# Two-layer network with cross-attention, gated expert mixtures and latent attention

A Trainium2 kernel in raw Bass, and a series of changes to it. Each change is traced through the code, then its result is given.

The kernel holds 16 tiles of 128 rows in SBUF and runs stage after stage, each stage giving each engine it uses its own program, with semaphores ordering the engines. Most matrix operands are kept as a bf16 high half and a bf16 remainder, and the three passes in `PASSES` add their products in PSUM. `norm_stage` can prefetch weights: the sync engine loads them while the scalar engine makes high halves and gpsimd makes remainders. In `cross_stage` a group is two tiles and eight steps; the tensor engine interleaves scores, transposes and value products of one group with side units from `PROJ` that prepare the next group. The scalar engine copies out high halves and takes exponentials, the vector engine makes remainders, maxima and the normalised output, and counts such as `s_low` and `s_ex` free the shared PSUM banks.

## The inputs

The reference program's inputs, by name, type and shape:

~~~text
x: float32 [16, 128, 256]
ctx_2048: float32 [16, 128, 512]
mask_BxS2_if0: int32 [16, 128]
g_xattn: float32 [2]
g_ffn: float32 [2]
L0_xattn_W_in: float32 [256, 256]
L0_xattn_b_in: float32 [256]
L0_xattn_g_res: float32 [256]
L0_xattn_g_init: float32 [512]
L0_ffn_Wg: float32 [256, 8]
L0_ffn_bg: float32 [8]
L0_ffn_W0: float32 [8, 256, 1024]
L0_ffn_b0: float32 [8, 1024]
L0_ffn_W1: float32 [8, 256, 1024]
L0_ffn_b1: float32 [8, 1024]
L0_ffn_W2: float32 [8, 1024, 256]
L0_ffn_b2: float32 [8, 256]
L1_xattn_Wq: float32 [256, 1024]
L1_xattn_Wkv: float32 [512, 2048]
L1_xattn_null_kv: float32 [2, 64]
L1_xattn_Wout: float32 [1024, 256]
L1_xattn_ln_scale: float32 [256]
L1_xattn_ln_bias: float32 [256]
L1_ffn_q_w: float32 [256, 256]
L1_ffn_q_b: float32 [256]
L1_ffn_k_w: float32 [256, 128]
L1_ffn_k_b: float32 [128]
L1_ffn_v_w: float32 [256, 128]
L1_ffn_v_b: float32 [128]
L1_ffn_o_w: float32 [256, 256]
L1_ffn_o_b: float32 [256]
L1_ffn_router_w: float32 [256, 8]
L1_ffn_router_b: float32 [8]
L1_ffn_w1: float32 [8, 256, 512]
L1_ffn_b1: float32 [8, 512]
L1_ffn_w2: float32 [8, 512, 256]
L1_ffn_b2: float32 [8, 256]
~~~

## The kernel

This version passes the check below. Parts that the changes do not touch are left out, as marked.

~~~python
import math
from contextlib import ExitStack
import concourse.bass as bass
from concourse import mybir
F32 = mybir.dt.float32
BF16 = mybir.dt.bfloat16
I32 = mybir.dt.int32
ACT = mybir.ActivationFunctionType
ALU = mybir.AluOpType
AX = mybir.AxisListType
P = 128
NT = 16
T = NT * P
D = 256
KD = D // P
CTX = 512
KC = CTX // P
E = 8
PASSES = ((0, 0), (0, 1), (1, 0))
LN_EPS = 1e-5
RMS_EPS = 1e-5
DECAY_EPS = 0.001
DECAY_DT = -math.log(-math.expm1(-DECAY_EPS))
XHEADS, XDH = 16, 64
LHEADS, LDH = 16, 8
XW = P + 1
def ts(start, size):
    return bass.ds(start, size)
AHEAD = 1
def start_ahead(sp, *sems):
    for sem in sems:
        sp.sem_inc(sem, AHEAD)
def wait_past_zero(eng, sem, value):
    if not isinstance(value, int) or value > 0:
        eng.wait_ge(sem, value)
class Chain:
    def __init__(self, eng, sem):
        self.eng, self.sem, self.n = eng, sem, 0
# ... lines 39 to 42 left out
class Scope(ExitStack):
# ... lines 44 to 47 left out
    def sb(self, name, shape, dt=F32):
        return self.enter_context(self.nc.sbuf_tensor(f"{self.stage}_{name}", shape, dt))
    def sem(self, name):
        self.sems.append(self.nc.alloc_semaphore(f"{self.stage}_{name}"))
        return self.sems[-1]
# ... lines 53 to 56 left out
    def block(self):
        return self.enter_context(self.nc.Block())
class Shared:
    def __init__(self, nc, scope):
        self.ps = scope.enter_context(nc.psum_tensor("banks", [P, 8, 512], F32))
# ... lines 62 to 68 left out
def tile_stats(eng, src, raw, done):
    for b in range(NT):
        eng.bn_stats(raw[:, b, :], src[:, b, :]).then_inc(done, 1)
# ... lines 72 to 81 left out
def depool_stage(nc, S, A):
    with Scope(nc, "dp") as c:
# ... lines 84 to 126 left out
        CONSTS = 7
        @block.sync
        def _(sp):
            start_ahead(sp, s_act, s_out, s_ztc, s_zt)
            sp.dma_start(lens[:, 0, :], A["mask_BxS2_if0"]).then_inc(s_len, 16)
            for q in range(4):
                sp.dma_start(S.x[:, 4 * q:4 * q + 4, :],
                             A["x"][4 * q:4 * q + 4].rearrange("b p d -> p b d")).then_inc(s_x, 16)
            sp.dma_start(win[:, :, :], A["L0_xattn_W_in"].rearrange("(c p) d -> p c d", p=P)).then_inc(s_win, 16)
            for q in range(4):
                sp.dma_start(ctx[:, 4 * q:4 * q + 4, :],
                             A["ctx_2048"][4 * q:4 * q + 4].rearrange("b p d -> p b d")).then_inc(s_ctx, 16)
# ... lines 139 to 160 left out
        def _(act):
# ... lines 162 to 182 left out
            with act.Fori(0, NT // 2) as i:
                for j in range(2):
                    b = 2 * i + j
                    act.wait_ge(s_zt, b + 1 + AHEAD)
                    act.wait_ge(s_out, b + AHEAD)
                    act.activation(zT[:, j, :], ps[:, j, 0:D], ACT.Copy).then_inc(s_ztc, 1)
        @block.tensor
        def _(pe):
# ... lines 191 to 229 left out
        def _(dve):
# ... lines 231 to 269 left out
            chain.link(dve.tensor_scalar(diff[:, :, :], diff[:, :, :], float(P - 1), part[:, :], ALU.min, ALU.subtract))
            dve.tensor_scalar(decay[:, :, :], diff[:, :, :], 0.0, None, ALU.max).then_inc(s_diff, 1)
            dve.wait_ge(s_root, 2)
            chain.link(dve.reciprocal(S.rstd[:, :], S.rstd[:, :]))
# ... lines 274 to 287 left out
            with dve.Fori(0, NT // 2) as i:
                for j in range(2):
                    b = 2 * i + j
                    dve.wait_ge(s_zt, b + AHEAD)
                    dve.tensor_scalar(z[:, j, :], S.x[:, ts(b, 1), :].squeeze(1), S.mean[:, ts(b, 1)],
                                      S.rstd[:, ts(b, 1)], ALU.subtract, ALU.mult).then_inc(s_z, 1)
                    dve.wait_ge(s_out, b + AHEAD)
                    dve.scalar_tensor_tensor(out=cg[:, j, :], in0=ctx[:, ts(b, 1), 0:D].squeeze(1),
# ... lines 296 to 300 left out
def norm_stage(nc, S, stage, prefetch=None, residual=None):
    UNITS, DEEP, LAG = NT // 2, 4, 2
    with Scope(nc, stage) as c:
# ... lines 304 to 310 left out
        def bank(u):
            return ps[:, u % DEEP, :].rearrange("p (t k s) -> p k t s", t=2, k=KD)
        def part(u, a):
            return S.zt[:, a, :, 2 * u * P:(2 * u + 2) * P].rearrange("p k (t s) -> p k t s", t=2)
        if prefetch:
            @block.sync
            def _(sp):
                prefetch.load_first(sp)
            @block.gpsimd
            def _(pool):
                prefetch.split_first(pool)
        @block.scalar
        def _(act):
            act.wait_ge(s_var, 1)
            act.activation(S.rstd[:, :], S.rstd[:, :], ACT.Sqrt).then_inc(s_root, 1)
            for u in range(UNITS):
                act.wait_ge(s_tr, u + 1)
                act.activation(part(u, 0), bank(u), ACT.Copy).then_inc(s_hi, 1)
                if prefetch and u < prefetch.firsts:
                    prefetch.high_first(act, u)
        @block.tensor
        def _(pe):
            for u in range(UNITS):
                pe.wait_ge(s_z, 2 * u + 2)
                if u >= DEEP:
                    pe.wait_ge(s_lo, u - DEEP + 1)
                for t in range(2):
                    for k in range(KD):
                        mm = pe.transpose(ps[:, u % DEEP, (t * KD + k) * P:(t * KD + k + 1) * P],
                                          z[:, u % DEEP, t, k * P:k * P + P], S.ident[:, :])
                mm.then_inc(s_tr, 1)
        @block.vector
        def _(dve):
# ... lines 344 to 350 left out
            for u in range(UNITS + LAG):
                if u < UNITS:
                    for t in range(2):
                        b = 2 * u + t
                        dve.tensor_scalar(z[:, u % DEEP, t, :], S.x[:, b, :], S.mean[:, b:b + 1], S.rstd[:, b:b + 1],
                                          ALU.subtract, ALU.mult).then_inc(s_z, 1)
                if u >= LAG:
                    dve.wait_ge(s_hi, u - LAG + 1)
                    dve.tensor_tensor(part(u - LAG, 1), bank(u - LAG), part(u - LAG, 0), ALU.subtract).then_inc(s_lo, 1)
                if residual is not None and u < UNITS:
                    dve.wait_ge(s_z, 2 * u + 2)
# ... lines 362 to 365 left out
def gate_stage(nc, S, stage, A, wg, bg, b2, gate, top_of_probs, factor=1.0, prefetch=None):
    with Scope(nc, stage) as c:
# ... lines 368 to 388 left out
        BANKS = 4
        @block.sync
        def _(sp):
            sp.dma_start(wraw[:, :, :], wg.rearrange("(k p) e -> p k e", p=P)).then_inc(s_w, 16)
            sp.dma_start(brow[:, :], bg.partition_broadcast(P)).then_inc(s_w, 16)
            for t in range(NT):
                sp.dma_start(b2rep[E * t:E * t + E, :], b2).then_inc(s_b2, 16)
        @block.gpsimd
        def _(pool):
            chain = Chain(pool, s_pool)
            chain.link(pool.memset(ones[:, :], 1.0))
            chain.link(pool.affine_select(out=own[:, :], in_=ones[:, :], compare_op=ALU.is_ge, fill=0.0,
                                          base=0, pattern=[[-E, NT]], channel_multiplier=1))
            chain.link(pool.affine_select(out=own[:, :], in_=own[:, :], compare_op=ALU.is_ge, fill=0.0,
                                          base=E - 1, pattern=[[E, NT]], channel_multiplier=-1))
            chain.link(pool.memset(earlier[:, :, :], 1.0))
            chain.link(pool.affine_select(out=earlier[:, :, :], in_=earlier[:, :, :], compare_op=ALU.is_ge, fill=0.0,
                                          base=-1, pattern=[[1, E], [-1, E]], channel_multiplier=0))
            pool.wait_ge(s_b2, 16 * NT)
            for u in range(NT // 2):
                pool.tensor_tensor(rhs[:, 2 * u:2 * u + 2, :], b2rep[:, :].unsqueeze(1).broadcast_to([P, 2, D]),
                                   own[:, 2 * u:2 * u + 2].unsqueeze(2).broadcast_to([P, 2, D]), ALU.mult).then_inc(s_rhs, 1)
        @block.scalar
        def _(act):
            act.wait_ge(s_sub, 1)
            act.activation(pr[:, :, :], pr[:, :, :], ACT.Exp).then_inc(s_exp, 1)
        @block.tensor
        def _(pe):
            pe.wait_ge(s_split, 2)
            for b in range(NT):
                n = 0
                for wp, ap in PASSES:
                    for k in range(KD):
                        mm = pe.matmul(ps[:, 7, b * E:b * E + E], S.zt[:, ap, k, b * P:b * P + P], w[:, wp, k, :],
                                       start=(n == 0), stop=(n == 3 * KD - 1))
                        n += 1
            mm.then_inc(s_lg, 1)
            pe.wait_ge(s_cw, 1)
            pe.transpose(ps[:, 6, 0:P], S.cw[:, :, :].rearrange("p t e -> p (t e)"), S.ident[:, :]).then_inc(s_cwT, 1)
            pe.wait_ge(s_cwTs, 1)
            for u in range(NT // 2):
                pe.wait_ge(s_rhs, u + 1)
                if u >= BANKS:
                    pe.wait_ge(s_res, u - BANKS + 1)
                pe.matmul(ps[:, u % BANKS, :], cwT[:, :], rhs[:, 2 * u:2 * u + 2, :].rearrange("p t d -> p (t d)"),
                          start=True, stop=True).then_inc(s_bias, 1)
        @block.vector
        def _(dve):
            chain = Chain(dve, s_dve)
            dve.wait_ge(s_w, 32)
            dve.tensor_copy(w[:, 0, :, :], wraw[:, :, :]).then_inc(s_split, 1)
            dve.wait_ge(s_split, 1)
            dve.tensor_tensor(w[:, 1, :, :], wraw[:, :, :], w[:, 0, :, :], ALU.subtract).then_inc(s_split, 1)
            dve.wait_ge(s_lg, 1)
            chain.link(dve.tensor_tensor(lg[:, :, :], ps[:, 7, 0:NT * E].rearrange("p (t e) -> p t e", e=E),
                                         brow[:, :].unsqueeze(1).broadcast_to([P, NT, E]), ALU.add))
            chain.link(dve.tensor_reduce(top[:, :], lg[:, :, :], AX.X, ALU.max))
            dve.tensor_tensor(pr[:, :, :], lg[:, :, :], top[:, :].unsqueeze(2).broadcast_to([P, NT, E]),
                              ALU.subtract).then_inc(s_sub, 1)
            dve.wait_ge(s_exp, 1)
            dve.wait_ge(s_pool, 5)
            def share(values):
                chain.link(dve.tensor_reduce(top[:, :], values, AX.X, ALU.add))
# ... lines 452 to 485 left out
class Ring:
    def __init__(self, nc, scope, mats):
        self.mats = mats
        self.n = len(mats)
        self.raw, self.split = [], []
        for i, m in enumerate(mats):
            rows, cols = m.shape[1], m.shape[2]
            self.raw.append(scope.sb(f"raw{i}", [P, rows // P, cols]))
            self.split.append([scope.sb(f"w{i}_{j}", [P, 2, rows // P, cols], BF16) for j in range(2)])
        self.s_turn = scope.sem("wturn")
        self.s_raw, self.s_split, self.s_free = scope.sem("wraw"), scope.sem("wsplit"), scope.sem("wfree")
        self.s_high, self.firsts = scope.sem("whigh"), self.n
    def load(self, sp, e, wait=True):
        if wait:
            sp.wait_ge(self.s_split, 2 * self.n * e)
        for raw, m in zip(self.raw, self.mats):
            src = m[e] if isinstance(e, int) else m[ts(e, 1)].squeeze(0)
            sp.dma_start(raw[:, :, :], src.rearrange("(k p) h -> p k h", p=P)).then_inc(self.s_raw, 16)
    def halves(self, pool, e, j, wait=True):
        pool.wait_ge(self.s_raw, 16 * self.n * (e + 1))
        if wait:
            pool.wait_ge(self.s_free, e - 1)
            pool.sem_inc(self.s_turn)
        for i in range(self.n):
            hi, lo = self.split[i][j][:, 0, :, :], self.split[i][j][:, 1, :, :]
            pool.tensor_copy(hi, self.raw[i][:, :, :]).then_inc(self.s_split, 1)
            pool.wait_ge(self.s_split, 2 * self.n * e + 2 * i + 1)
            pool.tensor_tensor(lo, self.raw[i][:, :, :], hi, ALU.subtract).then_inc(self.s_split, 1)
    def load_first(self, sp):
        self.load(sp, 0, wait=False)
    def high_first(self, act, i):
        act.wait_ge(self.s_raw, 16 * self.n)
        act.activation(self.split[i][0][:, 0, :, :], self.raw[i][:, :, :], ACT.Copy).then_inc(self.s_high, 1)
    def split_first(self, pool):
        for i in range(self.n):
            pool.wait_ge(self.s_high, i + 1)
            pool.tensor_tensor(self.split[i][0][:, 1, :, :], self.raw[i][:, :, :], self.split[i][0][:, 0, :, :],
                               ALU.subtract).then_inc(self.s_split, 2)
def expert_stage(nc, S, stage, ring, up_bias, gate_bias, hid):
    M = hid // P
    NB, BT = 4, 4
    W = BT * P
    LAG = 2
    HB = 4
    gated = up_bias is not None
    with Scope(nc, stage) as c:
        nb = 2 if gated else 1
# ... lines 533 to 542 left out
        GB, UB, YB = (0, 1), (2, 3), (4, 5)
        PRIMED = 2
        LOWS = AHEAD if gated else PRIMED
# ... lines 546 to 556 left out
        def _(sp):
            start_ahead(sp, s_y)
            if gated:
                start_ahead(sp, s_lo)
            sp.dma_start(brow[:, 0, :], gate_bias.rearrange("e (m p) -> (e m) p", p=P)).then_inc(s_b, 16)
            if gated:
                sp.dma_start(brow[:, 1, :], up_bias.rearrange("e (m p) -> (e m) p", p=P)).then_inc(s_b, 16)
            with sp.Fori(1, E) as e:
                ring.load(sp, e)
        @block.gpsimd
        def _(pool):
            ring.halves(pool, 1, 1, wait=False)
            with pool.Fori(1, E // 2) as pair:
                for j in range(2):
                    ring.halves(pool, 2 * pair + j, j)
        @block.scalar
        def _(act):
            act.wait_ge(s_bT, 1)
            act.activation(bcol[:, :, :], ps[:, 7, 0:nb * E * M].rearrange("p (b m) -> p b m", b=nb), ACT.Copy).then_inc(s_bcol, 1)
            act.wait_ge(s_bcol, 1)
            for j in range(PRIMED):
                act.activation(prime[:, 0, j:j + 1], bcol[:, 0, 0:1], ACT.Copy).then_inc(s_act, 1)
            def body(e, j, tb, first):
                for m in range(M):
                    s = (e * NB + tb) * M + m
                    act.wait_ge(s_gate, s + 1)
                    act.sem_inc(s_turn)
                    act.activation(acted[:, m % 2, :], ps[:, GB[m % 2], :], ACT.Silu if gated else ACT.Gelu,
                                   bias=bcol[:, 0, ts(e * M + m, 1)]).then_inc(s_act, 1)
            over_blocks(act, body, lambda e, j: None)
        @block.tensor
        def _(pe):
# ... lines 589 to 622 left out
            def body(e, j, tb, first):
                if first:
                    pe.wait_ge(ring.s_split, 2 * ring.n * (e + 1))
                for m in range(M):
                    up(e, j, tb, m)
# ... lines 628 to 638 left out
        def _(dve):
            dve.wait_ge(s_bcol, 1)
            for j in range(PRIMED):
                dve.tensor_copy(prime[:, 1, j:j + 1], bcol[:, 0, 0:1]).then_inc(s_prod if gated else s_lo, 1)
            def hidden(e, tb, m):
                s = (e * NB + tb) * M + m
# ... lines 645 to 656 left out
                dve.tensor_tensor(hg[:, m % HB, 1, :], prod[:, m % 2, :], hg[:, m % HB, 0, :],
                                  ALU.subtract).then_inc(s_lo, 1)
            def collect(e, tb):
                dve.wait_ge(s_down, (e * NB + tb + 1) * M)
# ... lines 661 to 673 left out
class CrossWeights:
    CHUNK = 2048
    SLOTS = 2
    def __init__(self, nc, scope, wq, wkv, wout):
        inner = wq.shape[1]
        self.q = scope.sb("wq", [P, 2, KD, inner], BF16)
        self.kv = scope.sb("wkv", [P, 2, KC, 2 * inner], BF16)
        self.out = scope.sb("wout", [P, 2, inner // P, D], BF16)
        self.raw = scope.sb("xraw", [P, self.SLOTS, self.CHUNK])
        self.s_raw = [scope.sem(f"xraw{i}") for i in range(self.SLOTS)]
        self.s_split = scope.sem("xsplit")
        self.parts = [(wq.rearrange("(k p) h -> p k h", p=P), lambda a: self.q[:, a, :, :])]
        self.parts += [(wkv[k * P:(k + 1) * P, :].unsqueeze(1), lambda a, k=k: self.kv[:, a, k:k + 1, :]) for k in range(KC)]
        self.parts += [(wout.rearrange("(m p) d -> p m d", p=P), lambda a: self.out[:, a, :, :])]
        self.n = self.firsts = len(self.parts)
        self.s_high = scope.sem("xhigh")
    def slot(self, i, like):
        return self.raw[:, i % self.SLOTS, :].rearrange("p (k h) -> p k h", k=like.shape[1])
    def load_first(self, sp):
        for i, (src, _) in enumerate(self.parts):
            if i >= self.SLOTS:
                sp.wait_ge(self.s_split, i - self.SLOTS + 1)
            sp.dma_start(self.slot(i, src), src).then_inc(self.s_raw[i % self.SLOTS], 16)
    def high_first(self, act, i):
        src, dst = self.parts[i]
        act.wait_ge(self.s_raw[i % self.SLOTS], 16 * (i // self.SLOTS + 1))
        act.activation(dst(0), self.slot(i, src), ACT.Copy).then_inc(self.s_high, 1)
    def split_first(self, pool):
        for i, (src, dst) in enumerate(self.parts):
            pool.wait_ge(self.s_high, i + 1)
            pool.tensor_tensor(dst(1), self.slot(i, src), dst(0), ALU.subtract).then_inc(self.s_split, 1)
def cross_stage(nc, S, A, cross):
    GB = 2
    NG = NT // GB
    W = GB * P
    INNER = XHEADS * XDH
    MI = INNER // P
    UNITS = XHEADS // 4
    STEPS = GB * UNITS
    SCALE = XDH ** -0.5
    with Scope(nc, "xa") as c:
# ... lines 715 to 739 left out
        s_cin = [c.sem(f"cin{i}") for i in range(2)]
        (s_rows, s_nkb, s_xb, s_side, s_high, s_low, s_sc, s_max, s_mx, s_ex, s_t, s_th, s_tl, s_pv, s_dn, s_pn,
         s_pnv, s_osum, s_o, s_rs, s_dve, s_stats, s_var, s_root, s_t1, s_lns, s_res) = (
            c.sem(n) for n in ("rows", "nkb", "xb", "side", "high", "low", "sc", "max", "mx", "ex", "t", "th", "tl",
                               "pv", "dn", "pn", "pnv", "osum", "o", "rs", "dve", "stats", "var", "root", "t1",
                               "lns", "res"))
        ps = S.ps
        SCB, TRB, SIDEB, PVB = (0, 1), (2, 3), (4, 5), 6
        block = c.block()
        PROJ = [("q", 0), ("ctx", 0), ("q", 1), ("ctx", 1), ("q", 2), ("k", 0), ("q", 3), ("k", 1), ("k", 2), ("k", 3),
                ("null", 0), ("v", 0), ("v", 1), ("null", 1), ("v", 2), ("v", 3)]
        ENDS = {1: ("ot", 0), 2: ("ot", 1), 3: ("out", 0)}
        def ending(s):
            return [ENDS[s % UNITS] + (s // UNITS - 1,)] if s % UNITS in ENDS else []
        def side(g, s):
            units = PROJ[2 * s:2 * s + 2] + ending(s)
            if isinstance(g, int):
                units = [u for u in units if (g < NG - 1 if len(u) == 2 else 2 * g + u[2] >= 0)]
            return units
        FULL = [u for s in range(STEPS) for u in PROJ[2 * s:2 * s + 2] + ending(s)]
        LAST_END = [ENDS[s] + (-1,) for s in (1, 2, 3)]
        ORDER = ([(-1, u) for u in PROJ] + [(g, u) for g in range(NG) for s in range(STEPS) for u in side(g, s)]
                 + [(NG, u) for u in LAST_END])
        any_kind = lambda u: True
        has_parts = lambda u: u[0] not in ("null", "out")
        def number(g, u, kind=any_kind):
            of_kind = [x for x in ORDER if kind(x[1])]
            if isinstance(g, int):
                return of_kind.index((g, u))
            return of_kind.index((1, u)) + len([x for x in FULL if kind(x)]) * (g - 1)
        def bank(g, u):
            assert len(FULL) % 2 == 0
            return ps[:, SIDEB[number(g if isinstance(g, int) else 1, u) % 2], :]
# ... lines 773 to 783 left out
        def over_groups(eng, before, body):
            for u in PROJ:
                before(u)
            body(0, 0, 0)
            with eng.Fori(0, NG // 2 - 1) as i:
                body(2 * i + 1, 1, i)
                body(2 * i + 2, 0, i + 1)
            body(NG - 1, 1, NG // 2 - 1)
        def unit(g, j, s):
            return g + s // STEPS, (j + s // STEPS) % 2, s % STEPS
        def exists(g, s):
            return not isinstance(g, int) or 0 <= g * STEPS + s < NG * STEPS
        @block.sync
        def _(sp):
            null = A["L1_xattn_null_kv"]
            for g in range(NG):
                if g >= 2:
                    sp.wait_ge(s_side, number(g - 3, ("ctx", 1)) + 1)
                sp.dma_start(cin[:, g % 2, :, :], A["ctx_2048"][GB * g:GB * g + GB].rearrange("b p d -> p b d")
                             ).then_inc(s_cin[g % 2], 16)
                if g == 0:
                    for h in range(2):
                        sp.dma_start(nk[h * XDH:(h + 1) * XDH, 0:1], null[0].rearrange("(p a) -> p a", a=1)).then_inc(s_rows, 16)
                    sp.dma_start(nv[:, :], null[1].partition_broadcast(P)).then_inc(s_rows, 16)
                    sp.dma_start(lns[:, :], A["L1_xattn_ln_scale"].partition_broadcast(P)).then_inc(s_rows, 16)
                    sp.dma_start(lnb[:, :], A["L1_xattn_ln_bias"].partition_broadcast(P)).then_inc(s_rows, 16)
        @block.gpsimd
        def _(pool):
            pool.wait_ge(s_lns, 2)
            pool.tensor_tensor(S.x[:, :, :], S.x[:, :, :], lnb[:, :].unsqueeze(1).broadcast_to([P, NT, D]),
                               ALU.add).then_inc(s_xb, 1)
            def null_values(b, e):
                pool.wait_ge(s_pn, b + 1)
                wait_past_zero(pool, s_osum, b)
                pool.tensor_tensor(pnv[:, :, :], pn[:, e, :].unsqueeze(2).broadcast_to([P, XHEADS, XDH]),
                                   nv[:, :].unsqueeze(1).broadcast_to([P, XHEADS, XDH]), ALU.mult).then_inc(s_pnv, 1)
            null_values(0, 0)
            with pool.Fori(0, NT // 2 - 1) as i:
                null_values(2 * i + 1, 1)
                null_values(2 * i + 2, 0)
            null_values(NT - 1, 1)
        @block.scalar
        def _(act):
            def high(g, u, j):
                if not has_parts(u):
                    return
                dst, k = destination(u, j, 0)
                act.wait_ge(s_side, number(g, u) + 1)
                act.activation(dst, bank(g, u).rearrange("p (k s) -> p k s", k=k), ACT.Copy).then_inc(s_high, 1)
            def exps(g, j, s):
                e, u = s // UNITS, s % UNITS
                n = g * STEPS + s
                act.wait_ge(s_mx, g * (STEPS // 2) + s // 2 + 1)
                wait_past_zero(act, s_t, n - 3)
                for i in range(4):
                    h = 4 * u + i
                    ex = act.activation(pexp[:, (u // 2) % 2, h % 8, :], ps[:, SCB[h % 2], (h % 8) // 2 * P:((h % 8) // 2 + 1) * P],
                                        ACT.Exp, bias=nmx[:, e, h:h + 1], scale=SCALE, accum_out=sums[:, e, h:h + 1])
                ex.then_inc(s_ex, 1)
                if u == UNITS - 1:
                    act.wait_ge(s_dn, g * GB + e + 1)
                    act.activation(pn[:, e, :], dn[:, e, :], ACT.Exp).then_inc(s_pn, 1)
            def turned(g, s):
                act.wait_ge(s_t, g * STEPS + s + 1)
                act.activation(pt[:, s % 2, 0, :], ps[:, TRB[s % 2], :], ACT.Copy).then_inc(s_th, 1)
            def before(u):
                high(-1, u, 0)
                if u == PROJ[-1]:
                    exps(0, 0, 0)
                    exps(0, 0, 1)
# ... lines 854 to 869 left out
        def _(pe):
            def side_unit(g, u, j, half):
                kind, i = u[:2]
                wait_past_zero(pe, s_low, number(g, u) - 1)
                out = bank(g, u)
                if kind == "ctx":
# ... lines 876 to 879 left out
                elif kind in ("k", "q"):
                    if u == ("k", 0):
                        pe.wait_ge(s_low, number(g, ("ctx", 1)) + 1)
                    w, ks = (cross.kv, KC) if kind == "k" else (cross.q, KD)
                    for m in (2 * i, 2 * i + 1):
# ... lines 885 to 898 left out
                elif kind == "null":
                    pe.wait_ge(s_low, number(g, ("q", 3)) + 1)
                    for m in range(MI):
                        for n, (wp, ap) in enumerate(PASSES):
                            mm = pe.matmul(out[:, 2 * m:2 * m + 2], qt[:, j, ap, m, i * P:i * P + P], nkb[:, wp, :],
                                           start=(n == 0), stop=(n == 2))
                elif kind == "ot":
                    pe.wait_ge(s_o, GB * g + u[2] + 1)
                    flat = o[:, :, :].rearrange("p h d -> p (h d)")
                    for k in range(4):
                        mm = pe.transpose(out[:, k * P:k * P + P], flat[:, (4 * i + k) * P:(4 * i + k + 1) * P], S.ident[:, :])
                else:
                    pe.wait_ge(s_low, number(g, ("ot", 1, u[2])) + 1)
                    n = 0
                    for m in range(MI):
                        for wp, ap in PASSES:
                            mm = pe.matmul(out[:, 0:D], ot[:, ap, m, :], cross.out[:, wp, m, :],
                                           start=(n == 0), stop=(n == 3 * MI - 1))
                            n += 1
                mm.then_inc(s_side, 1)
            def scores(g, j, s):
                e, u = s // UNITS, s % UNITS
                wait_past_zero(pe, s_ex, g * STEPS + s)
                pe.wait_ge(s_low, number(g - 1, ("k", 1 if s == 0 else 3)) + 1)
                for m in range(2 * u, 2 * u + 4):
                    for n, (wp, ap) in enumerate(PASSES):
                        for p in range(2):
                            rows, at = slice(p * XDH, (p + 1) * XDH), (m % 4) * P
                            mm = pe.matmul(ps[:, SCB[p], at:at + P], qt[rows, j, ap, m, e * P:e * P + P],
                                           kt[rows, j, wp, m, e * P:e * P + P], start=(n == 0), stop=(n == 2))
                mm.then_inc(s_sc, 1)
            def turn(g, s):
                wait_past_zero(pe, s_tl, g * STEPS + s - 1)
                pe.wait_ge(s_ex, g * STEPS + s + 1)
                for i in range(4):
                    mm = pe.transpose(ps[:, TRB[s % 2], i * P:i * P + P], pexp[:, (s // 2) % 2, 4 * (s % 2) + i, :], S.ident[:, :])
                mm.then_inc(s_t, 1)
            def values(g, j, s):
                e, u = s // UNITS, s % UNITS
                pe.wait_ge(s_tl, g * STEPS + s + 1)
                if u == 0:
                    wait_past_zero(pe, s_osum, g * GB + e)
                    pe.wait_ge(s_low, number(g - 1, ("v", 2 * e + 1)) + 1)
                for i in range(4):
                    h = 4 * u + i
                    for n, (wp, ap) in enumerate(PASSES):
                        mm = pe.matmul(ps[:, PVB + h // 8, (h % 8) * XDH:(h % 8 + 1) * XDH], pt[:, u % 2, ap, i * P:(i + 1) * P],
                                       v[:, j, wp, e, h * XDH:(h + 1) * XDH], start=(n == 0), stop=(n == 2))
                mm.then_inc(s_pv, 1)
            def before(u):
                if u == ("null", 0):
                    pe.wait_ge(s_nkb, 1)
                side_unit(-1, u, 0, 0)
                if u == PROJ[-1]:
                    scores(0, 0, 0)
            def body(g, j, half):
                for s in range(STEPS):
                    if s % 2 == 0 and exists(g, s + 2):
                        scores(*unit(g, j, s + 2))
                    turn(g, s)
# ... lines 959 to 970 left out
        def _(dve):
# ... lines 972 to 981 left out
            def low(g, u, j):
                kind, i = u[:2]
                if has_parts(u):
                    dst, k = destination(u, j, 1)
                    dve.wait_ge(s_high, number(g, u, has_parts) + 1)
                    dve.tensor_tensor(dst, bank(g, u).rearrange("p (k s) -> p k s", k=k), destination(u, j, 0)[0],
                                      ALU.subtract).then_inc(s_low, 1)
                    return
                dve.wait_ge(s_side, number(g, u) + 1)
                if kind == "null":
                    dve.tensor_scalar(nnull[:, j, i, :], bank(g, u)[:, 0:XHEADS], -SCALE, None, ALU.mult).then_inc(s_low, 1)
                else:
                    tile = ts(GB * g + u[2], 1)
                    dve.tensor_copy(o2[:, tile, :].squeeze(1), bank(g, u)[:, 0:D]).then_inc(s_low, 1)
                    dve.wait_ge(s_low, number(g, u) + 1)
                    dve.bn_stats(raw[:, tile, :].squeeze(1), o2[:, tile, :].squeeze(1)).then_inc(s_stats, 1)
            def maxima(g, j, s):
                e, u = s // UNITS, s % UNITS
                n = g * (STEPS // 2) + s // 2
                dve.wait_ge(s_sc, n + 1)
                for p in range(2):
                    dve.tensor_reduce(mx[:, e, 4 * u + p:4 * u + 8:2], ps[:, SCB[p], :].rearrange("p (h k) -> p h k", h=4),
                                      AX.X, ALU.max).then_inc(s_max, 1)
                hs = slice(4 * u, 4 * u + 8)
                dve.wait_ge(s_max, 2 * n + 2)
                dve.scalar_tensor_tensor(out=nmx[:, e, hs], in0=mx[:, e, hs], scalar=-SCALE, in1=nnull[:, j, e, hs],
                                         op0=ALU.mult, op1=ALU.min).then_inc(s_mx, 1)
                if u == UNITS - 2:
                    dve.wait_ge(s_mx, n + 1)
                    dve.tensor_tensor(dn[:, e, :], nmx[:, e, :], nnull[:, j, e, :], ALU.subtract).then_inc(s_dn, 1)
            def turned(g, s):
                dve.wait_ge(s_th, g * STEPS + s + 1)
                dve.tensor_tensor(pt[:, s % 2, 1, :], ps[:, TRB[s % 2], :], pt[:, s % 2, 0, :], ALU.subtract).then_inc(s_tl, 1)
            def add_null(b, e):
                dve.wait_ge(s_pn, b + 1)
                dve.tensor_tensor(rsum[:, :], sums[:, e, :], pn[:, e, :], ALU.add).then_inc(s_rs, 1)
                dve.wait_ge(s_rs, 2 * b + 1)
                dve.reciprocal(rsum[:, :], rsum[:, :]).then_inc(s_rs, 1)
                dve.wait_ge(s_pnv, b + 1)
                dve.wait_ge(s_pv, (b + 1) * UNITS)
                dve.tensor_tensor(o[:, :, :], ps[:, PVB:PVB + 2, :].rearrange("p b (h d) -> p (b h) d", d=XDH),
                                  pnv[:, :, :], ALU.add).then_inc(s_osum, 1)
            def normalise(b):
                dve.wait_ge(s_osum, b + 1)
                dve.wait_ge(s_rs, 2 * b + 2)
                dve.tensor_tensor(o[:, :, :], o[:, :, :], rsum[:, :].unsqueeze(2).broadcast_to([P, XHEADS, XDH]),
                                  ALU.mult).then_inc(s_o, 1)
            def before(u):
                low(-1, u, 0)
                if u == PROJ[-1]:
                    dve.wait_ge(s_low, len(PROJ))
                    maxima(0, 0, 0)
            def body(g, j, half):
                for s in range(STEPS):
                    turned(g, s)
                    if s == STEPS - 2 and exists(g, s + 2):
                        dve.wait_ge(s_low, number(g, ("null", 0)) + 1)
                    if s % 2 == 0 and exists(g, s + 2):
                        maxima(*unit(g, j, s + 2))
                    units = side(g, s)
                    for u in units[:1]:
                        low(g, u, 1 - j)
                    ended = s % UNITS == 0 and exists(g, s - 1)
                    if ended:
                        add_null(g * GB + s // UNITS - 1, (s // UNITS - 1) % 2)
                    for u in units[1:]:
                        low(g, u, 1 - j)
                    if ended:
                        normalise(g * GB + s // UNITS - 1)
            over_groups(dve, before, body)
            add_null(NT - 1, 1)
            normalise(NT - 1)
            for u in LAST_END:
                low(NG, u, 0)
            dve.wait_ge(s_stats, NT)
            combine_stats(dve, chain, raw, S.mean[:, :], S.rstd[:, :], tmp[:, :], D)
            dve.tensor_scalar(S.rstd[:, :], S.rstd[:, :], 1e-6, None, ALU.add).then_inc(s_var, 1)
            dve.wait_ge(s_root, 1)
            chain.link(dve.reciprocal(S.rstd[:, :], S.rstd[:, :]))
            dve.wait_ge(s_xb, 1)
            for b in range(NT + 1):
                if b < NT:
                    dve.scalar_tensor_tensor(out=o2[:, b, :], in0=o2[:, b, :], scalar=S.mean[:, b:b + 1],
                                             in1=lns[:, :], op0=ALU.subtract, op1=ALU.mult).then_inc(s_t1, 1)
                if b > 0:
                    dve.wait_ge(s_t1, b)
                    dve.scalar_tensor_tensor(out=S.x[:, b - 1, :], in0=o2[:, b - 1, :], scalar=S.rstd[:, b - 1:b],
                                             in1=S.x[:, b - 1, :], op0=ALU.mult, op1=ALU.add).then_inc(s_res, 1)
def latent_stage(nc, S, A):
    U = LHEADS // 4
    LAT = LHEADS * LDH
    SCALE = LDH ** -0.5
    with Scope(nc, "la") as c:
# ... lines 1075 to 1100 left out
        SCB, TRB, PJB, PVB, OUTB = (0, 1), (2, 3), 4, (5, 6), 7
        def exists(b, u=0):
            return not isinstance(b, int) or 0 <= b * U + u < NT * U
        def unit(b, j, u):
            return b + u // U, (j + u // U) % 2, u % U
# ... lines 1106 to 1115 left out
        def _(sp):
            rows = lambda m: m.rearrange("(k p) c -> p k c", p=P)
            sp.dma_start(wraw[:, :, 0:D], rows(A["L1_ffn_q_w"])).then_inc(s_w, 16)
            sp.dma_start(wraw[:, :, D:D + LAT], rows(A["L1_ffn_k_w"])).then_inc(s_w, 16)
            sp.dma_start(wraw[:, :, D + LAT:], rows(A["L1_ffn_v_w"])).then_inc(s_w, 16)
            sp.dma_start(brow[0:1, :].rearrange("a (h r) -> a h r", r=LDH),
                         A["L1_ffn_q_b"].rearrange("(a h r) -> a h r", a=1, h=LHEADS)[:, :, 0:LDH]).then_inc(s_b, 16)
            sp.dma_start(brow[1:2, :], A["L1_ffn_k_b"].rearrange("(a n) -> a n", a=1)).then_inc(s_b, 16)
            sp.dma_start(brow[2:4, :], A["L1_ffn_o_b"].rearrange("(a n) -> a n", a=2)).then_inc(s_b, 16)
            sp.dma_start(vrow[:, :], A["L1_ffn_v_b"].partition_broadcast(P)).then_inc(s_b, 16)
            sp.dma_start(ow[:, :], A["L1_ffn_o_w"][0:LAT, :]).then_inc(s_b, 16)
        @block.gpsimd
        def _(pool):
            chain = Chain(pool, s_pool)
            chain.link(pool.memset(ones[:, :], 1.0))
            chain.link(pool.affine_select(out=own[:, :], in_=ones[:, :], compare_op=ALU.is_ge, fill=0.0,
                                          base=0, pattern=[[-LDH, LHEADS]], channel_multiplier=1))
            chain.link(pool.affine_select(out=own[:, :], in_=own[:, :], compare_op=ALU.is_ge, fill=0.0,
                                          base=LDH - 1, pattern=[[LDH, LHEADS]], channel_multiplier=-1))
            chain.link(pool.memset(km[:, :, :, :], 0.0))
            with pool.Fori(0, NT // 2) as i:
                for j in range(2):
                    pool.wait_ge(s_k, 2 * i + j + 1)
                    for u in range(U):
                        rows, hs = slice(32 * u, 32 * u + 32), slice(4 * u, 4 * u + 4)
                        pool.tensor_tensor(km[rows, j, hs, :], kT[rows, j, :].unsqueeze(1).broadcast_to([32, 4, P]),
                                           own[rows, hs].unsqueeze(2).broadcast_to([32, 4, P]), ALU.mult).then_inc(s_km, 1)
        @block.scalar
        def _(act):
            def exps(b, j, u):
                n = b * U + u
                act.wait_ge(s_mx, n + 1)
                wait_past_zero(act, s_t, n - 1)
                for i in range(4):
                    h = 4 * u + i
                    ex = act.activation(pexp[:, u % 2, i, :], ps[:, SCB[u % 2], i * P:(i + 1) * P], ACT.Exp,
                                        bias=nmx[:, j, h:h + 1], scale=SCALE, accum_out=sums[:, j, h:h + 1])
                ex.then_inc(s_ex, 1)
            def turned(b, j, u):
                act.wait_ge(s_t, b * U + u + 1)
                act.activation(pt[:, u % 2, 0, :], ps[:, TRB[u % 2], :], ACT.Copy).then_inc(s_th, 1)
            def output(b):
                act.wait_ge(s_mla, b + 1)
# ... lines 1159 to 1175 left out
        def _(pe):
# ... lines 1177 to 1187 left out
            def scores(b, j, u):
                pe.wait_ge(s_km, b * U + u + 1)
                wait_past_zero(pe, s_ex, b * U + u - 1)
                pe.matmul(ps[:, SCB[u % 2], :], qT[:, j, :], km[:, j, 4 * u:4 * u + 4, :].rearrange("p h k -> p (h k)"),
                          start=True, stop=True).then_inc(s_sc, 1)
            def turn(b, j, u):
                wait_past_zero(pe, s_tl, b * U + u - 1)
                pe.wait_ge(s_ex, b * U + u + 1)
                for i in range(4):
                    mm = pe.transpose(ps[:, TRB[u % 2], i * P:i * P + P], pexp[:, u % 2, i, :], S.ident[:, :])
                mm.then_inc(s_t, 1)
# ... lines 1199 to 1235 left out
            pe.transpose(ps[:, 0, 0:4], brow[:, :], S.ident[0:4, 0:4]).then_inc(s_bT, 1)
            pe.wait_ge(s_split, 6)
            project(0, 0)
            pe.wait_ge(s_bcol, 1)
# ... lines 1240 to 1246 left out
        def _(dve):
# ... lines 1248 to 1251 left out
            for i, part in enumerate(parts):
                for k in range(KD):
                    hi, lo = (w[:, a, k, i, :].rearrange("p (h r) -> p h r", r=LDH) for a in range(2))
                    dve.tensor_copy(hi, part[:, k, :, :]).then_inc(s_vp, 1)
                    dve.wait_ge(s_vp, KD * i + k + 1)
                    dve.tensor_tensor(lo, part[:, k, :, :], hi, ALU.subtract).then_inc(s_split, 1)
            dve.wait_ge(s_bT, 1)
            dve.tensor_copy(bcol[:, :], ps[:, 0, 0:4]).then_inc(s_bcol, 1)
            dve.wait_ge(s_bcol, 1)
            SPLITS = 3 * KD
# ... lines 1262 to 1265 left out
            def projected_v(b, j):
# ... lines 1267 to 1269 left out
                dve.wait_ge(s_vp, 2 * b + 2 + SPLITS)
                dve.tensor_tensor(v[:, j, 1, :], vf[:, j, :], v[:, j, 0, :], ALU.subtract).then_inc(s_v, 1)
            def maxima(b, j, u):
                hs = slice(4 * u, 4 * u + 4)
                dve.wait_ge(s_sc, b * U + u + 1)
                dve.tensor_reduce(mx[:, j, hs], ps[:, SCB[u % 2], :].rearrange("p (h k) -> p h k", h=4), AX.X,
                                  ALU.max).then_inc(s_max, 1)
                dve.wait_ge(s_max, b * U + u + 1)
                dve.tensor_scalar(nmx[:, j, hs], mx[:, j, hs], -SCALE, None, ALU.mult).then_inc(s_mx, 1)
            def turned(b, j, u):
                dve.wait_ge(s_th, b * U + u + 1)
                dve.tensor_tensor(pt[:, u % 2, 1, :], ps[:, TRB[u % 2], :], pt[:, u % 2, 0, :], ALU.subtract).then_inc(s_tl, 1)
            def normalise(b, j):
                dve.reciprocal(rsum[:, j, :], sums[:, j, :]).then_inc(s_rs, 1)
                dve.wait_ge(s_rs, b + 1)
                dve.wait_ge(s_pv, b * U + U)
                dve.tensor_tensor(ao[:, j, :, :], ps[:, PVB[j], 0:LAT].rearrange("p (h d) -> p h d", d=LDH),
                                  rsum[:, j, :].unsqueeze(2).broadcast_to([P, LHEADS, LDH]), ALU.mult).then_inc(s_ao, 1)
            def copy_out(b, j):
                dve.wait_ge(s_aoT, b + 1)
                dve.tensor_copy(aoT[:, j, :], ps[:, OUTB, 0:P]).then_inc(s_aoc, 1)
# ... lines 1291 to 1326 left out
        def _(sp):
            for q in range(4):
                sp.dma_start(out[4 * q:4 * q + 4].rearrange("b p d -> p b d"), S.x[:, 4 * q:4 * q + 4, :]).then_inc(s_out, 16)
            sp.wait_ge(s_out, 64)
def build(nc, A, out, upto=99, skip=0):
    with Scope(nc, "g") as g:
        S = Shared(nc, g)
# ... lines 1334 to 1353 left out
_INS = ["x", "ctx_2048", "mask_BxS2_if0", "g_xattn", "g_ffn", "L0_xattn_W_in", "L0_xattn_b_in", "L0_xattn_g_res",
# ... lines 1355 to 1359 left out
def kernel(**inputs):
# ... lines 1361 to 1366 left out
    for name in _INS:
        a = _np.ascontiguousarray(inputs[name])
        arrays[f"in_{name}_dram"] = a
        args[name] = nc.dram_tensor(f"in_{name}_dram", a.shape, _mybir.dt.from_np(a.dtype), kind="ExternalInput").ap()
    out = nc.dram_tensor("out_0_dram", (NT, P, D), F32, kind="ExternalOutput").ap()
# ... lines 1372 to 1375 left out
~~~

## The check

Each version is built for the chip and then run in the instruction-level simulator with its race detector on. The run must end, and the outputs must be finite and agree with the reference within bounds. A version can fail by a data race (a PSUM bank conflict among them), a semaphore race, a deadlock, NaN or inf, wrong values, a read of memory that it has not written, or a refusal by the build. The simulator fills memory that was never written with NaN and refuses most reads of bytes that still belong to an earlier tile.

## Change 1, to the kernel above

~~~diff
--- before.py
+++ after.py
@@ -326,8 +326,6 @@
             for u in range(UNITS):
                 act.wait_ge(s_tr, u + 1)
                 act.activation(part(u, 0), bank(u), ACT.Copy).then_inc(s_hi, 1)
-                if prefetch and u < prefetch.firsts:
-                    prefetch.high_first(act, u)
         @block.tensor
         def _(pe):
             for u in range(UNITS):
@@ -494,7 +492,6 @@
             self.split.append([scope.sb(f"w{i}_{j}", [P, 2, rows // P, cols], BF16) for j in range(2)])
         self.s_turn = scope.sem("wturn")
         self.s_raw, self.s_split, self.s_free = scope.sem("wraw"), scope.sem("wsplit"), scope.sem("wfree")
-        self.s_high, self.firsts = scope.sem("whigh"), self.n
     def load(self, sp, e, wait=True):
         if wait:
             sp.wait_ge(self.s_split, 2 * self.n * e)
@@ -513,14 +510,8 @@
             pool.tensor_tensor(lo, self.raw[i][:, :, :], hi, ALU.subtract).then_inc(self.s_split, 1)
     def load_first(self, sp):
         self.load(sp, 0, wait=False)
-    def high_first(self, act, i):
-        act.wait_ge(self.s_raw, 16 * self.n)
-        act.activation(self.split[i][0][:, 0, :, :], self.raw[i][:, :, :], ACT.Copy).then_inc(self.s_high, 1)
     def split_first(self, pool):
-        for i in range(self.n):
-            pool.wait_ge(self.s_high, i + 1)
-            pool.tensor_tensor(self.split[i][0][:, 1, :, :], self.raw[i][:, :, :], self.split[i][0][:, 0, :, :],
-                               ALU.subtract).then_inc(self.s_split, 2)
+        self.halves(pool, 0, 0, wait=False)
 def expert_stage(nc, S, stage, ring, up_bias, gate_bias, hid):
     M = hid // P
     NB, BT = 4, 4
@@ -685,22 +676,19 @@
         self.parts = [(wq.rearrange("(k p) h -> p k h", p=P), lambda a: self.q[:, a, :, :])]
         self.parts += [(wkv[k * P:(k + 1) * P, :].unsqueeze(1), lambda a, k=k: self.kv[:, a, k:k + 1, :]) for k in range(KC)]
         self.parts += [(wout.rearrange("(m p) d -> p m d", p=P), lambda a: self.out[:, a, :, :])]
-        self.n = self.firsts = len(self.parts)
-        self.s_high = scope.sem("xhigh")
+        self.n = 2 * len(self.parts)
     def slot(self, i, like):
         return self.raw[:, i % self.SLOTS, :].rearrange("p (k h) -> p k h", k=like.shape[1])
     def load_first(self, sp):
         for i, (src, _) in enumerate(self.parts):
             if i >= self.SLOTS:
-                sp.wait_ge(self.s_split, i - self.SLOTS + 1)
+                sp.wait_ge(self.s_split, 2 * (i - self.SLOTS + 1))
             sp.dma_start(self.slot(i, src), src).then_inc(self.s_raw[i % self.SLOTS], 16)
-    def high_first(self, act, i):
-        src, dst = self.parts[i]
-        act.wait_ge(self.s_raw[i % self.SLOTS], 16 * (i // self.SLOTS + 1))
-        act.activation(dst(0), self.slot(i, src), ACT.Copy).then_inc(self.s_high, 1)
     def split_first(self, pool):
         for i, (src, dst) in enumerate(self.parts):
-            pool.wait_ge(self.s_high, i + 1)
+            pool.wait_ge(self.s_raw[i % self.SLOTS], 16 * (i // self.SLOTS + 1))
+            pool.tensor_copy(dst(0), self.slot(i, src)).then_inc(self.s_split, 1)
+            pool.wait_ge(self.s_split, 2 * i + 1)
             pool.tensor_tensor(dst(1), self.slot(i, src), dst(0), ALU.subtract).then_inc(self.s_split, 1)
 def cross_stage(nc, S, A, cross):
     GB = 2
@@ -1012,7 +1000,7 @@
             def turned(g, s):
                 dve.wait_ge(s_th, g * STEPS + s + 1)
                 dve.tensor_tensor(pt[:, s % 2, 1, :], ps[:, TRB[s % 2], :], pt[:, s % 2, 0, :], ALU.subtract).then_inc(s_tl, 1)
-            def add_null(b, e):
+            def normalise(b, e):
                 dve.wait_ge(s_pn, b + 1)
                 dve.tensor_tensor(rsum[:, :], sums[:, e, :], pn[:, e, :], ALU.add).then_inc(s_rs, 1)
                 dve.wait_ge(s_rs, 2 * b + 1)
@@ -1021,7 +1009,6 @@
                 dve.wait_ge(s_pv, (b + 1) * UNITS)
                 dve.tensor_tensor(o[:, :, :], ps[:, PVB:PVB + 2, :].rearrange("p b (h d) -> p (b h) d", d=XDH),
                                   pnv[:, :, :], ALU.add).then_inc(s_osum, 1)
-            def normalise(b):
                 dve.wait_ge(s_osum, b + 1)
                 dve.wait_ge(s_rs, 2 * b + 2)
                 dve.tensor_tensor(o[:, :, :], o[:, :, :], rsum[:, :].unsqueeze(2).broadcast_to([P, XHEADS, XDH]),
@@ -1041,16 +1028,12 @@
                     units = side(g, s)
                     for u in units[:1]:
                         low(g, u, 1 - j)
-                    ended = s % UNITS == 0 and exists(g, s - 1)
-                    if ended:
-                        add_null(g * GB + s // UNITS - 1, (s // UNITS - 1) % 2)
+                    if s % UNITS == 0 and exists(g, s - 1):
+                        normalise(g * GB + s // UNITS - 1, (s // UNITS - 1) % 2)
                     for u in units[1:]:
                         low(g, u, 1 - j)
-                    if ended:
-                        normalise(g * GB + s // UNITS - 1)
             over_groups(dve, before, body)
-            add_null(NT - 1, 1)
-            normalise(NT - 1)
+            normalise(NT - 1, 1)
             for u in LAST_END:
                 low(NG, u, 0)
             dve.wait_ge(s_stats, NT)
~~~

The prefetched bf16 high halves in `Ring` (expert 0) and `CrossWeights` move from the scalar engine to gpsimd, which now makes both halves, and `add_null` is folded into `normalise` in `cross_stage`. Two things are to be checked: whether every threshold on `s_split`, including `self.n` and those in `load_first`, matches the increments now made, and whether `normalise`, placed before the second side unit's `low`, waits only on work not needing that `low`.

`self.halves(pool, 0, 0, wait=False)` increments `s_split` twice per matrix, so expert 0 leaves it at 2 * `self.n`, the count from which `load` and the next `halves` start. `CrossWeights` has 1 + 4 + 1 = 6 parts. Part i raises `s_split` to 2i + 1 with its high half, `pool.wait_ge(self.s_split, 2 * i + 1)` holds the subtraction for it, and the subtraction makes 2i + 2. The total is 12, which is `self.n`. `load_first` refills the slot of part i - 2 at `2 * (i - self.SLOTS + 1)` = 2(i - 2) + 2, after both reads of that part. The thresholds match.

In `body`, `normalise` runs at s = 0 and 4, where `ending` is empty and the side units are N and N + 1, or none in the last group. Its waits on `s_pn`, `s_pnv` and `s_pv` stand at the line where `add_null` had them, between the two `low` calls, and concern tile b of step s - 1. `side_unit` for N + 1 awaits at its head `number(g, u) - 1` = N lows, through unit N - 1. The folded part adds waits on `s_osum` and `s_rs`, both raised by vector instructions just ahead of it. None of these needs the second `low`.

Verdict: it passes the check.

Result: the version passed the check.

## Change 2, on top of change 1

This one passes the check and is taken as given; later changes start from it.

~~~diff
--- before.py
+++ after.py
@@ -734,7 +734,7 @@
         ps = S.ps
         SCB, TRB, SIDEB, PVB = (0, 1), (2, 3), (4, 5), 6
         block = c.block()
-        PROJ = [("q", 0), ("ctx", 0), ("q", 1), ("ctx", 1), ("q", 2), ("k", 0), ("q", 3), ("k", 1), ("k", 2), ("k", 3),
+        PROJ = [("ctx", 0), ("ctx", 1), ("k", 0), ("q", 0), ("k", 1), ("q", 1), ("k", 2), ("q", 2), ("k", 3), ("q", 3),
                 ("null", 0), ("v", 0), ("v", 1), ("null", 1), ("v", 2), ("v", 3)]
         ENDS = {1: ("ot", 0), 2: ("ot", 1), 3: ("out", 0)}
         def ending(s):
@@ -907,7 +907,7 @@
             def scores(g, j, s):
                 e, u = s // UNITS, s % UNITS
                 wait_past_zero(pe, s_ex, g * STEPS + s)
-                pe.wait_ge(s_low, number(g - 1, ("k", 1 if s == 0 else 3)) + 1)
+                pe.wait_ge(s_low, number(g - 1, ("q", 1 if s == 0 else 3)) + 1)
                 for m in range(2 * u, 2 * u + 4):
                     for n, (wp, ap) in enumerate(PASSES):
                         for p in range(2):
@@ -934,7 +934,7 @@
                                        v[:, j, wp, e, h * XDH:(h + 1) * XDH], start=(n == 0), stop=(n == 2))
                 mm.then_inc(s_pv, 1)
             def before(u):
-                if u == ("null", 0):
+                if u == ("k", 0):
                     pe.wait_ge(s_nkb, 1)
                 side_unit(-1, u, 0, 0)
                 if u == PROJ[-1]:
~~~

## Change 3, on top of change 2

~~~diff
--- before.py
+++ after.py
@@ -906,14 +906,13 @@
                 mm.then_inc(s_side, 1)
             def scores(g, j, s):
                 e, u = s // UNITS, s % UNITS
-                wait_past_zero(pe, s_ex, g * STEPS + s)
-                pe.wait_ge(s_low, number(g - 1, ("q", 1 if s == 0 else 3)) + 1)
-                for m in range(2 * u, 2 * u + 4):
+                wait_past_zero(pe, s_ex, g * STEPS + s - 1)
+                pe.wait_ge(s_low, number(g - 1, ("q", s if s < 2 else 3)) + 1)
+                for i in range(4):
+                    m, rows = (4 * u + i) // 2, slice((i % 2) * XDH, (i % 2 + 1) * XDH)
                     for n, (wp, ap) in enumerate(PASSES):
-                        for p in range(2):
-                            rows, at = slice(p * XDH, (p + 1) * XDH), (m % 4) * P
-                            mm = pe.matmul(ps[:, SCB[p], at:at + P], qt[rows, j, ap, m, e * P:e * P + P],
-                                           kt[rows, j, wp, m, e * P:e * P + P], start=(n == 0), stop=(n == 2))
+                        mm = pe.matmul(ps[:, SCB[u % 2], i * P:(i + 1) * P], qt[rows, j, ap, m, e * P:e * P + P],
+                                       kt[rows, j, wp, m, e * P:e * P + P], start=(n == 0), stop=(n == 2))
                 mm.then_inc(s_sc, 1)
             def turn(g, s):
                 wait_past_zero(pe, s_tl, g * STEPS + s - 1)
~~~

`scores` now computes four heads of one step into the single bank `SCB[u % 2]`, with its `s_ex` and `s_low` thresholds changed to match. Two things are to be checked: whether the calls of `scores` in `before` and `body` produce the scores of every step, and whether the bank and column given to each head are those that `maxima` and `exps` read.

`before` calls `scores(0, 0, 0)`, and `body` calls it only under `if s % 2 == 0`, for step s + 2. So s is always even and u is 0 or 2. A call now covers heads 4u to 4u + 3, which leaves heads 4–7 and 12–15 of every tile unscored: one fault.

`SCB[u % 2]` is then always bank 0, with head i at column i * 128. `exps` reads head 1 from bank 1, so the placement does not match either. Inside the first call, head 0 takes `rows` 0–63 and head 1 takes 64–127, two row tiles of the array, and both write bank 0 on all 128 partitions. The third pass of head 0 is followed at once by the first pass of head 1, with no wait between. The Trainium skill's PSUM page says that writes from different row tiles of one tiling mode into one bank and quadrant collide, with an error from 4 fp32 columns per matmul up; these are 128 columns wide. The version it starts from gave each half its own bank through `SCB[p]`.

The collision is met first: `maxima` and `exps` can only follow `s_sc`, raised by this call's last matmul.

Verdict: it fails with a data race.

Result: the version failed with a data race.

~~~text
PsumBankConflict: PSUM bank conflict (core 0): PE WRITE(banks) and the earlier PE WRITE(banks) both use PSUM bank 0, partitions 0-31, and nothing orders them: the earlier instruction is PE instruction #6679 and engine PE is only synchronized with PE instructions through #6652. PSUM collision: two Tensor Engine matmuls from different row tiles (stationary operands at SBUF partitions 0 and 64, tiling mode 64x128) write the same PSUM bank quadrant (partitions 0-127 and 0-127) without ordering. The PE array runs different row tiles of one tiling mode concurrently; on trn2 this is NRT error 1004 (PSUM_COLLISION) at 4 or more fp32 columns per matmul and silently wrong sums at 1-2 columns. Order the two with a semaphore wait, or put them on different banks. (neuron-cc's scheduler fences such pairs, in a pass concourse does not run; Tile serializes the accesses to each PSUM bank.)
[cut]
~~~

## Change 4, on top of change 2

~~~diff
--- before.py
+++ after.py
@@ -985,17 +985,15 @@
                     dve.bn_stats(raw[:, tile, :].squeeze(1), o2[:, tile, :].squeeze(1)).then_inc(s_stats, 1)
             def maxima(g, j, s):
                 e, u = s // UNITS, s % UNITS
-                n = g * (STEPS // 2) + s // 2
-                dve.wait_ge(s_sc, n + 1)
-                for p in range(2):
-                    dve.tensor_reduce(mx[:, e, 4 * u + p:4 * u + 8:2], ps[:, SCB[p], :].rearrange("p (h k) -> p h k", h=4),
-                                      AX.X, ALU.max).then_inc(s_max, 1)
-                hs = slice(4 * u, 4 * u + 8)
-                dve.wait_ge(s_max, 2 * n + 2)
+                hs = slice(4 * u, 4 * u + 4)
+                dve.wait_ge(s_sc, g * STEPS + s + 1)
+                dve.tensor_reduce(mx[:, e, hs], ps[:, SCB[u % 2], :].rearrange("p (h k) -> p h k", h=4), AX.X,
+                                  ALU.max).then_inc(s_max, 1)
+                dve.wait_ge(s_max, g * STEPS + s + 1)
                 dve.scalar_tensor_tensor(out=nmx[:, e, hs], in0=mx[:, e, hs], scalar=-SCALE, in1=nnull[:, j, e, hs],
                                          op0=ALU.mult, op1=ALU.min).then_inc(s_mx, 1)
-                if u == UNITS - 2:
-                    dve.wait_ge(s_mx, n + 1)
+                if u == UNITS - 1:
+                    dve.wait_ge(s_mx, g * STEPS + s + 1)
                     dve.tensor_tensor(dn[:, e, :], nmx[:, e, :], nnull[:, j, e, :], ALU.subtract).then_inc(s_dn, 1)
             def turned(g, s):
                 dve.wait_ge(s_th, g * STEPS + s + 1)
~~~

`maxima` now reduces four heads of one step from bank `SCB[u % 2]`, counts `s_sc`, `s_max` and `s_mx` per step, and computes `dn` at `u == UNITS - 1`. Two things are to be checked: whether the `s_sc` values it awaits are reached by the increments `scores` makes, and whether its calls from `before` and `body` fill all of `nmx` and signal `s_mx` and `s_dn` as `exps` requires.

`scores` is called with even steps only; one call scores eight heads into both banks and raises `s_sc` once. `maxima(0, 0, 0)` awaits `g * STEPS + s + 1` = 1, which the call in `before` reaches. For step 2 it awaits 3, while the second call makes 2. The third call, for step 4, awaits `s_ex` at 4, and the exponentials of steps 2 and 3 need `s_mx` at 2 from that same `maxima`. This is a circle, and a second fault.

`maxima(0, 0, 0)` now fills `nmx` only for `hs` = 0 to 3 and raises `s_mx` to 1. The scalar engine's `before` runs `exps(0, 0, 0)` and then `exps(0, 0, 1)`. The latter awaits `g * (STEPS // 2) + s // 2 + 1` = 1, already there, and its `s_t` threshold of -2 is skipped. It takes `bias=nmx[:, e, h:h + 1]` for heads 4 to 7, which were never written; the next `maxima` has u = 2 and aims at 8 to 11.

This read is met first, since it needs only `s_mx` at 1 while the vector engine stalls later, in `body`. With u never 3, `s_dn` is not raised either.

Verdict: it reads memory that it has not written, or goes out of bounds.

Result: the version read memory that it had not written, or went out of bounds.

~~~text
RuntimeError: Attempt to read data for sbuf tensor xa_nmx (id: 97) accessed memory that's uninitialized
~~~
